# A change to a kernel

A Trainium2 kernel in Tile for eight cores. Each change is traced through the code before it is run; then its result is given, and at the end why.

## The inputs

From the reference program:

~~~python
kernel_name = 'mk_adj_resnorm_d4_adj_512_a15b75'
~~~

The reference program's inputs, by name, type and shape, before any split over the cores:

~~~text
x: bfloat16 [128, 128, 512]
adj: bfloat16 [128, 128]
L0_gnn_b: bfloat16 [128]
L1_gnn_Wq: bfloat16 [512, 512]
L1_gnn_bq: bfloat16 [512]
L1_gnn_Wk: bfloat16 [512, 512]
L1_gnn_bk: bfloat16 [512]
L1_gnn_Wv: bfloat16 [512, 512]
L1_gnn_bv: bfloat16 [512]
L1_gnn_Wo: bfloat16 [512, 512]
L1_gnn_bo: bfloat16 [512]
L2_gnn_W: bfloat16 [512, 512]
L2_gnn_a: bfloat16 [1024, 1]
L2_gnn_beta: bfloat16 [1]
L3_gnn_weight: bfloat16 [512, 512]
L3_gnn_bias: bfloat16 [512]
~~~

## The kernel

This version passes the check below. Lines that stand in the diff are not repeated here, as marked.

~~~python
# ... lines 1 to 3 stand in the diff
F32 = mybir.dt.float32
ACTF = mybir.ActivationFunctionType
# ... lines 6 to 52 stand in the diff
        o("t1", "DVE", 840, ["t0"], fr="S")
        o("g0", "POOL", 1000, ["t0"])
        o("g1", "POOL", 1000, ["t1", "g0"])
        o("e0", "ACT", 525, ["g0"])
        o("e1", "ACT", 525, ["g1"])
        o("pt", "PE", 2 * M, ["e0", "e1"], al="PT")
        o("pc", "ACT", 910, ["pt"], fr="PT")
        o("av", "PE", 300, ["pc", "vc"], al="AV")
        o("n0", "DVE", 430, ["av"])
        o("n1", "DVE", 430, ["av", "n0"], fr="AV")
# ... lines 63 to 140 stand in the diff
        t = heapq.heappop(ev)
        while ev and ev[0] == t:
            heapq.heappop(ev)
        for k in [k for k in bankfree if k[0] <= t]:
            banks += k[1]
            bankfree.remove(k)
        for e in ready:
            if free[e] > t:
                continue
            best = None
            for n, r in ready[e].items():
                if r > t:
                    continue
                x = ops[n]
                if x["al"]:
                    wd = width.get(x["al"], 1)
                    late = x["al"] in ("Z2", "SP", "EP", "AT", "GT", "U", "YT", "Z4", "OT", "AV", "PT")
                    if banks - wd < (0 if late else RES):
                        continue
                if best is None or pri[n] < pri[best]:
                    best = n
            if best is None:
                continue
            n = best
            x = ops[n]
            del ready[e][n]
            f = t + x["d"]
            free[e] = f
            end[n] = f
            out.append((t, n))
            left -= 1
            heapq.heappush(ev, f)
            if x["al"]:
                banks -= width.get(x["al"], 1)
            if x["fr"]:
                bankfree.append((f + lat, width.get(x["fr"], 1)))
                heapq.heappush(ev, f + lat)
            for s in succ[n]:
# ... lines 179 to 185 stand in the diff
def input_shard_spec():
    return {"x": (("core_a", "core_b", "hbm"), None, None)}
def kernel(tc, ins, outs):
    nc = tc.nc
    out = outs[0]
    v, a, pe, g = nc.vector, nc.scalar, nc.tensor, nc.gpsimd
    x = ins["x"]
    with (
        tc.sbuf_pool(name="const", bufs=1) as cp,
        tc.sbuf_pool(name="work", bufs=4) as wp,
        tc.sbuf_pool(name="mid", bufs=3) as mp,
        tc.tile_pool(name="land", bufs=1, space=bass.MemoryType.DRAM) as lp,
        tc.psum_pool(name="ps", bufs=8) as pp,
    ):
# ... lines 200 to 276 stand in the diff
            d[name] = pool.tile(shape, dt, name=name)
            return d[name]
        def f_a(b):
            D[b]["A"] = bank([128, 512], F32)
            pe.matmul(D[b]["A"][:], lhsT=adjT[:], rhs=xall[:, b, :], start=True, stop=True)
        def f_am(b):
            v.reduce_max(amax[:, b : b + 1], D[b]["A"][:], AX.X)
        def f_b1(b):
            st = wp.tile([128, 6], F32, name="st1")
# ... lines 286 to 301 stand in the diff
            pt = D[b]["xt"] = bank([128, 8, 128], BF)
# ... lines 303 to 333 stand in the diff
                    pr = slice(hf * 64, hf * 64 + 64)
                    pe.matmul(d["S"][hf][:, hp, :], lhsT=qT[pr, hp, ns], rhs=kT[pr, hp, ns], start=True, stop=True)
            w(d, "nmx", [128, 2, 4], F32)
            w(d, "Sm", [128, 2, 4, 128], F32, mp)
            w(d, "P", [128, 2, 4, 128], BF, mp)
        def f_t(b, hf):
            d = D[b]
            for hp in range(4):
                v.tensor_tensor_reduce(d["Sm"][:, hf, hp, :], d["S"][hf][:, hp, :], mask[:], -1.0, 3.0e38, ALU.add, ALU.min, d["nmx"][:, hf, hp : hp + 1])
        def f_g(b, hf):
            d = D[b]
            g.tensor_tensor(d["Sm"][:, hf], d["nmx"][:, hf].unsqueeze(2).to_broadcast([128, 4, 128]), d["Sm"][:, hf], ALU.subtract)
        def f_e(b, hf):
            d = D[b]
            a.activation(d["P"][:, hf], d["Sm"][:, hf], ACTF.Exp)
        def f_pt(b):
            d = D[b]
            d["pt"] = bank([128, 8, 128], BF)
            for hf in range(2):
                for hp in range(4):
                    pe.transpose(d["pt"][:, hf * 4 + hp, :], d["P"][:, hf, hp, :], ident[:])
        def f_pc(b):
            d = D[b]
            a.copy(w(d, "PT", [128, 8, 128], BF, mp)[:], d["pt"][:])
        def f_av(b):
            d = D[b]
            d["po"] = [bank([128, 4, 65], F32) for _ in range(2)]
            for hf in range(2):
                for hp in range(4):
                    pe.matmul(d["po"][hf][:, hp, :], lhsT=d["PT"][:, hf * 4 + hp, :], rhs=vbs[b % 3][:, 2 * hp + hf, :], start=True, stop=True)
            w(d, "o", [128, 4, 2, 64], BF, mp)
        def f_n(b, hf):
            d = D[b]
            po = d["po"][hf]
            rsum = wp.tile([128, 4, 1], F32, name="rsum")
            v.reciprocal(rsum[:], po[:, :, 64:65])
            v.tensor_tensor(d["o"][:, :, hf, :], po[:, :, 0:64], rsum[:].to_broadcast([128, 4, 64]), ALU.mult)
        def f_ot(b):
            d = D[b]
            d["ot"] = bank([128, 8, 128], BF)
            for c in range(4):
                pe.transpose(d["ot"][:, c, :], d["o"][:, c].rearrange("p h e -> p (h e)"), ident[:])
        def f_oc(b):
            d = D[b]
            a.copy(w(d, "oT", [128, 4, 128], BF, mp)[:], d["ot"][:, 0:4, :])
        def f_wo(b):
            d = D[b]
            z = d["z2"] = bank([128, 512], F32)
            for c in range(4):
                pe.matmul(z[:], lhsT=d["oT"][:, c, :], rhs=W["o"][:, c, :], start=(c == 0), stop=False)
# ... lines 384 to 394 stand in the diff
            v.bn_stats(st[:], src)
            mv = w(d, f"mv{i}", [128, 2], F32)
            v.bn_aggr(mv[:], st[:])
            v.tensor_scalar(mv[:, 1:2], mv[:, 1:2], EPS, None, ALU.add)
        def rstd(d, i, shift):
            rs = w(d, f"rs{i}", [128, 1], F32)
            g.tensor_tensor(rs[:], d[f"mv{i}"][:, 1:2], mhalf[:, 0:1], ALU.pow)
            if shift:
                g.tensor_scalar(w(d, f"nm{i}", [128, 1], F32)[:], d[f"mv{i}"][:, 0:1], rs[:, 0:1], -1.0, ALU.mult, ALU.mult)
        def f_b2(b):
            stats(D[b], D[b]["z2"][:], 2)
        def f_s2(b):
            d = D[b]
            v.scalar_tensor_tensor(w(d, "s2", [128, 2], F32)[:], nswa[:], d["mv2"][:, 0:1], d["sp"][:], ALU.mult, ALU.add)
        def f_r2(b):
            rstd(D[b], 2, True)
        def f_x2(b):
            d = D[b]
            a.activation(w(d, "x2", [128, 512])[:], d["z2"][:], ACTF.Identity, bias=d["nm2"][:, 0:1], scale=d["rs2"][:, 0:1])
# ... lines 414 to 420 stand in the diff
            pe.matmul(d["ep"][:], lhsT=ones[:], rhs=d["dg"][:], start=True, stop=True)
        def f_y(b):
            d = D[b]
            a.activation(w(d, "y", [128, 128], F32)[:], d["ep"][:], ACTF.Identity, bias=d["s1"][:, 0:1], scale=1.0)
        def f_ee(b):
            d = D[b]
            e = wp.tile([128, 128], F32, name="e")
            v.scalar_tensor_tensor(e[:], d["y"][:], 0.2, d["y"][:], ALU.mult, ALU.max)
            w(d, "em", [128, 128], F32)
            w(d, "mx2", [128, 1], F32)
            v.tensor_tensor_reduce(d["em"][:], e[:], adjf[:], 1.0, -3.0e38, ALU.mult, ALU.max, d["mx2"][:])
            v.tensor_scalar(d["mx2"][:], d["mx2"][:], -1.0, None, ALU.mult)
        def f_p2(b):
            d = D[b]
            a.activation(w(d, "P2", [128, 128])[:], d["em"][:], ACTF.Exp, bias=d["mx2"][:, 0:1], scale=1.0, accum_out=w(d, "sm2", [128, 1], F32)[:])
        def f_d2(b):
            d = D[b]
            v.reciprocal(d["sm2"][:], d["sm2"][:])
            v.tensor_scalar(w(d, "dg2", [128, 128])[:], ident[:], d["sm2"][:, 0:1], None, ALU.mult)
        def f_at(b):
            d = D[b]
            d["at"] = bank([128, 128], F32)
            pe.matmul(d["at"][:], lhsT=d["P2"][:], rhs=d["dg2"][:], start=True, stop=True)
        def f_ab(b):
            d = D[b]
            v.tensor_tensor(w(d, "attB", [128, 128])[:], d["at"][:], identb[:], ALU.add)
        def f_gt(b):
            d = D[b]
            d["gt"] = bank([128, 4, 128], F32)
            for c in range(4):
                pe.matmul(d["gt"][:, c, :], lhsT=d["x2"][:, c * 128 : c * 128 + 128], rhs=d["attB"][:], start=True, stop=True)
        def f_gc(b):
            d = D[b]
            a.copy(w(d, "gT", [128, 4, 128], BF, mp)[:], d["gt"][:])
        def f_u(b):
            d = D[b]
            d["u"] = bank([128, 512], F32)
            for c in range(4):
                pe.matmul(d["u"][:], lhsT=d["gT"][:, c, :], rhs=W["w"][:, c, :], start=(c == 0), stop=(c == 3))
        def f_tt(b):
            d = D[b]
            a.activation(w(d, "t", [128, 512], BF, mp)[:], d["u"][:], ACTF.Exp)
# ... lines 463 to 471 stand in the diff
            rstd(D[b], 3, False)
        def f_x3(b):
            d = D[b]
            v.tensor_scalar(w(d, "x3", [128, 512], BF, mp)[:], d["z3"][:], d["mv3"][:, 0:1], d["rs3"][:, 0:1], ALU.subtract, ALU.mult)
        def f_3b(b):
            d = D[b]
            g.tensor_tensor(w(d, "x3b", [128, 512], BF, mp)[:], d["x3"][:], b3_bc[:], ALU.add)
        def f_yt(b):
            d = D[b]
            d["yt"] = bank([128, 4, 128], F32)
            for c in range(4):
                pe.matmul(d["yt"][:, c, :], lhsT=d["x3"][:, c * 128 : c * 128 + 128], rhs=nadjT[:], start=True, stop=True)
        def f_yc(b):
            d = D[b]
            a.copy(w(d, "yT", [128, 4, 128], BF, mp)[:], d["yt"][:])
        def f_z4(b):
            d = D[b]
            z = d["z4"] = bank([128, 512], F32)
            for c in range(4):
                pe.matmul(z[:], lhsT=d["yT"][:, c, :], rhs=W["g"][:, c, :], start=(c == 0), stop=False)
            pe.matmul(z[:], lhsT=ident[:], rhs=d["x3b"][:], start=False, stop=True)
        def f_b4(b):
            stats(D[b], D[b]["z4"][:], 4)
        def f_r4(b):
            rstd(D[b], 4, True)
# ... lines 497 to 518 stand in the diff
        X1 = {"x1": f_x1, "xt": f_xt, "xc": f_xc}
# ... lines 520 to 527 stand in the diff
        deg = cp.tile([128, 1], F32, name="deg")
        dpos = cp.tile([128, 1], F32, name="dpos")
        dinv = cp.tile([128, 1], F32, name="dinv")
        adjd = wp.tile([128, 128], F32, name="y")
# ... lines 532 to 582 stand in the diff
~~~

## The check

Each version is built for the chip and then run in the instruction-level simulator with its race detector on. The run must end, and the outputs must be finite and agree with the reference within bounds. A version can fail by a data race, a semaphore race, a deadlock, NaN or inf, wrong values, a read of memory that it has not written, or a refusal by the build. The simulator fills memory that was never written with NaN and refuses most reads of bytes that still belong to an earlier tile. Tile gives a tile its slot at its first write; tiles of one tag take their slots in the order in which the code first writes them, while other ready work may be reordered; a deadlock over slots is found when the kernel is built. The race detector takes semaphore waits and drains, with what follows from them, as order. Queue order serves between TensorE's matmuls and transposes, except in the row-tile case below; on another engine it does not order a compute instruction's write after an earlier compute instruction's read, whatever the distance. It also counts as data races, when nothing orders them, two engines on one PSUM bank and 32-partition quadrant, reads included; two matmuls from different row tiles of one tiling mode into one bank and quadrant; and two Pool instructions in which different Q7 cores both read or both write the same 16 partitions, the cores being counted from each operand's start partition. A wait on an engine's compute instruction covers its earlier compute instructions. Most reads of SBUF or PSUM bytes last written under another tensor's name are refused, padding included.

## Change 1, to the kernel above

~~~diff
--- before.py
+++ after.py
@@ -1,3 +1,5 @@
+import functools
+import heapq
 from concourse import bass, mybir
 from concourse.masks import make_identity
 BF = mybir.dt.bfloat16
@@ -6,47 +8,75 @@
 ALU = mybir.AluOpType
 AX = mybir.AxisListType
 NB = 16
-NS = 4
 EPS = 1e-5
 URGENCY = {
-    "z4": 10400, "kc": -12000, "t1": 8500, "a": 700, "e": -3400, "oc": 7000, "u": -4500, "r3": -700,
-    "at": -600, "b1": 5000, "qc": 1000, "n1": -13000, "pc": -6900, "ab": -2300, "r4": 11000, "3b": 7600,
-    "b4": -200, "xb": 9100, "q": 3000, "x2": 12300, "e0": -2500, "d2": 2500, "cf": -3000, "z3": 3300,
-    "f": -2200, "p2": 8500, "snd": -5100, "gc": -10600, "t": 13800, "y": -14000, "m": 5800, "ep": -13500,
-    "cst": 2800, "e1": -2200, "xc": -9200, "dg": -10800, "pt": 1700, "xt": -10700, "yt": 1200, "rf": -2400,
-    "yc": -9200, "g0": -6500, "vc": 3300, "x1": -8600, "r2": 5000, "g1": -3600, "b3": 0, "b2": 2300,
-    "am": -3100, "k": -2300, "t0": 2000, "sc": 0, "av": 200, "x3": -6500, "n0": -10000, "wo": -500,
-    "s2": -500, "gt": -1000, "ot": 100,
+    "bm": 14400, "w": 700, "sm": -17800, "am": -4800, "r2": 20300, "snd": -5100, "k2": 9500, "bd": 16900,
+    "g0": 17100, "ep": -1000, "n1": 100, "sp": 1600, "n0": 3700, "wc1": -5200, "kc": -1800, "opn": 15600,
+    "k3": -5000, "sd": 4300, "x2": 10700, "cf": -17300, "k4": -1800, "e0": -6400, "rf": 7800, "t": 1800,
+    "t1": -9400, "vc": 3500, "p2": -20100, "k5": -16700, "wo": -3700, "s1": -10900, "yt": 0, "x3": -10600,
+    "r3": -14600, "xc": -1100, "oc0": -8800, "f": -14600, "k1": 2100, "wc0": -1400, "z3": -16600, "xb": 17100,
+    "pc": 3900, "b1": 6100, "gc": -2200, "x1": -600, "ot": 300, "ot0": 7500, "ab": -8000, "v": 14400,
+    "3b": -3400, "oc": 5800, "s2": -1000, "od": -12600, "om": 14000, "ot1": 1700, "wd": -13200, "g1": 4900,
+    "dg": 800, "m": -13600, "xt": 0, "oc1": -900, "a": -100, "yc": 16100, "u": -600, "qc": 10200,
+    "pt": 7000, "r4": 5000, "d2": 1300, "t0": 1000, "z4": -1200, "b4": -15800, "b3": -3400, "b2": -1800,
+    "wm": 300, "e": 300, "y": -900, "sc": 800, "at": -1500, "wt1": 1300, "k": -200, "e1": 400,
+    "q": -200, "gt": 1900, "av": 200, "wt0": 600,
 }
-def plan(NB, T=9500, RES=3, LOOK=3, XA=(4500, 9500, 16000, 17500), jitter=None, lat=200, same=70, S=1.0, WARM=0):
-    M = int(262 * S)
+GROUPS = ((0, 1), (1, 1), (2, 2), (4, 4), (8, 4), (12, 4))
+GROUP = [(gi, b - s) for gi, (s, n) in enumerate(GROUPS) for b in range(s, s + n)]
+ROUNDS = ((0, 5), (5, 5), (10, 6))
+IN_DRAM = (4, 9, 10, 11)
+def plan(NB, T, RES, jitter, lat=200, same=70, M=262):
     ops = {}
-    def op(n, e, d, deps=(), al=None, fr=None, rel=0):
-        ops[n] = dict(e=e, d=d, deps=list(deps), al=al, fr=fr, rel=rel)
+    def op(n, e, d, deps=(), al=None, fr=None, rel=0, lag=()):
+        ops[n] = dict(e=e, d=d, deps=list(deps), al=al, fr=fr, rel=rel, lag=dict(lag))
     def use(tile, b, n, writer, *readers):
         if b >= n:
             ops[writer, b]["deps"] += [(r, b - n) for r in readers]
+    XA = (4200, 4600, 9000, 12500, 17500, 20500)
+    WA = {"q": 6200, "k": 7900, "v": 10600, "w": 14100, "o": 15800, "g": 19000}
+    op("k1", "DVE", 350, rel=6000)
+    op("k2", "POOL", 505, ["k1"])
+    op("k3", "DVE", 250, ["k2"])
+    op("k4", "PE", 450, ["k3"], al="C")
+    op("k5", "DVE", 450, ["k4"], fr="C")
+    for c in "wo":
+        for h in "01":
+            op(c + "t" + h, "PE", 2 * M, [], al="C" + c + h, rel=WA[c])
+            op(c + "c" + h, "ACT", 910, [c + "t" + h], fr="C" + c + h)
+        op(c + "m", "PE", 450, [c + "c0", c + "c1"] + (["wd"] if c == "o" else []), al="C" + c)
+        op(c + "d", "DVE", 80, [c + "m"], fr="C" + c)
+    op("bm", "PE", 4 * M, [], al="Cb", rel=WA["o"])
+    op("bd", "DVE", 610, ["bm"], fr="Cb")
+    op("sm", "PE", 350, ["od"], al="Cs")
+    op("sd", "DVE", 150, ["sm"], fr="Cs")
+    for n in list(ops):
+        ops[n, 0] = ops.pop(n)
+        ops[n, 0]["deps"] = [(d, 0) for d in ops[n, 0]["deps"]]
+    for k, (s, n) in enumerate(ROUNDS):
+        op(("opn", k), "POOL", 150)
     for b in range(NB):
-        gi, i = divmod(b, 4)
+        gi, i = GROUP[b]
+        gs, gn = GROUPS[gi]
         o = lambda n, e, d, deps=(), **k: op((n, b), e, d, [x if isinstance(x, tuple) else (x, b) for x in deps], **k)
         o("a", "PE", M, al="A", rel=XA[gi])
         o("am", "DVE", 600, ["a"], fr="A")
         o("b1", "DVE", 680, ["am"], rel=XA[gi])
-        if i == 3:
-            o("cf", "DVE", 300, [("am", b - k) for k in range(4)] + [("b1", b - k) for k in range(4)])
+        if i == gn - 1:
+            bs = range(gs, gs + gn)
+            o("cf", "DVE", 250, [(n, c) for n in ("am", "b1") for c in bs])
             o("rf", "POOL", 800, ["cf"])
-        o("x1", "DVE", 325, [("rf", 4 * gi + 3)])
+        o("x1", "DVE", 325, [("rf", gs + gn - 1)])
         o("xt", "PE", M, ["x1"], al="XT")
         o("xc", "ACT", 480, ["xt"], fr="XT")
-        o("xb", "POOL", 1110, ["x1", ("cst", 0)])
-        if i == 3:
+        o("xb", "POOL", 1110, ["x1", ("bd", 0)])
+        if i == gn - 1:
+            dep = [("xc", c) for c in bs]
             for oc in range(4):
-                dep = [("xc", 4 * gi + k) for k in range(4)]
-                op(("q", gi, oc), "PE", 4 * M, dep, al="Q")
-                op(("qc", gi, oc), "ACT", 575, [("q", gi, oc)], fr="Q")
-                op(("k", gi, oc), "PE", 4 * M, dep, al="K")
-                op(("kc", gi, oc), "ACT", 575, [("k", gi, oc)], fr="K")
-        o("v", "PE", 4 * M, ["xc"], al="V")
+                for n in "qk":
+                    op((n, gi, oc), "PE", gn * M, dep, al=n, rel=WA[n])
+                    op((n + "c", gi, oc), "ACT", 150 + 107 * gn, [(n, gi, oc)], fr=n)
+        o("v", "PE", 4 * M, ["xc"], al="V", rel=WA["v"])
         o("vc", "ACT", 480, ["v"], fr="V")
         o("sc", "PE", 3 * M, [(n, gi, oc) for n in ("qc", "kc") for oc in range(4)], al="S")
         o("t0", "DVE", 840, ["sc"])
@@ -63,78 +93,80 @@
         o("ot", "PE", M, ["n0", "n1"], al="OT")
         o("oc", "ACT", 480, ["ot"], fr="OT")
         o("wo", "PE", 5 * M, ["oc", "xb"], al="Z2")
-        o("sp", "PE", 250, ["oc", ("cst", 0)], al="SP")
+        o("sp", "PE", 250, ["oc", ("wd", 0), ("od", 0), ("sd", 0)], al="SP")
         o("b2", "DVE", 750, ["wo"])
-        o("s2", "DVE", 75, ["b2", "sp"], fr="SP")
+        o("s2", "DVE", 135, ["b2", "sp"], fr="SP")
         o("r2", "POOL", 840, ["b2"])
         o("x2", "ACT", 670, ["r2"], fr="Z2")
-        o("dg", "DVE", 240, ["s2", "r2"])
+        o("dg", "DVE", 225, ["s2", "r2"])
+        o("s1", "POOL", 235, ["s2", "r2"])
         o("ep", "PE", 70, ["dg"], al="EP")
-        o("y", "ACT", 255, ["ep"], fr="EP")
+        o("y", "ACT", 255, ["ep", "s1"], fr="EP")
         o("e", "DVE", 495, ["y"])
         o("p2", "ACT", 390, ["e"])
         o("d2", "DVE", 240, ["p2"])
         o("at", "PE", 70, ["d2"], al="AT")
-        o("ab", "DVE", 205, ["at"], fr="AT")
+        o("ab", "DVE", 205, ["at", ("k5", 0)], fr="AT")
         o("gt", "PE", M, ["ab", "x2"], al="GT")
         o("gc", "ACT", 480, ["gt"], fr="GT")
         o("u", "PE", 4 * M, ["gc"], al="U")
         o("t", "ACT", 480, ["u"])
-        o("m", "DVE", 605, ["u"])
-        o("z3", "DVE", 605, ["m", "t"], fr="U")
+        o("m", "DVE", 605, ["u", "t"], fr="U")
+        o("w", "DVE", 205, ["t"])
+        o("z3", "POOL", 1110, ["m", "w"])
         o("b3", "DVE", 750, ["z3"])
         o("r3", "POOL", 505, ["b3"])
         o("x3", "DVE", 330, ["r3"])
         o("3b", "POOL", 1110, ["x3"])
-        o("yt", "PE", M, ["x3"], al="YT")
+        o("yt", "PE", M, ["x3", ("k5", 0)], al="YT")
         o("yc", "ACT", 480, ["yt"], fr="YT")
         o("z4", "PE", 5 * M, ["yc", "3b"], al="Z4")
         o("b4", "DVE", 750, ["z4"])
         o("r4", "POOL", 840, ["b4"])
         o("f", "ACT", 670, ["r4"], fr="Z4")
-        o("snd", "POOL", 100, ["f"])
+        o("snd", "POOL", 150, ["f"])
+        o("bc", "DMA", 2950, ["snd"], lag={("snd", b): 400})
+        o("ou", "DMA", 6350 if b in IN_DRAM else 3200, ["bc"], lag={("bc", b): 1400})
         for n, w, *r in (
             (3, "t0", "g1", "e1"), (3, "e0", "pt"), (3, "pc", "av"), (3, "vc", "av"), (3, "n0", "ot"), (3, "oc", "wo", "sp"),
-            (4, "xb", "wo"), (4, "x2", "m", "gt"), (4, "dg", "ep"), (4, "y", "e"), (4, "e", "p2"), (4, "p2", "at"), (4, "d2", "at"),
-            (4, "ab", "gt"), (3, "gc", "u"), (3, "t", "z3"), (3, "m", "z3"), (3, "z3", "x3"), (3, "x3", "3b", "yt"),
+            (4, "xb", "wo"), (4, "x2", "m", "gt"), (4, "dg", "ep"), (4, "s1", "y"), (4, "y", "e"), (4, "e", "p2"), (4, "p2", "at"), (4, "d2", "at"),
+            (4, "ab", "gt"), (3, "gc", "u"), (3, "t", "w"), (3, "w", "z3"), (3, "m", "z3"), (3, "z3", "x3"), (3, "x3", "3b", "yt"),
             (3, "3b", "z4"), (3, "yc", "z4"), (4, "f", "snd"),
         ):
             use(None, b, n, w, *r)
-    op(("cst", 0), "PE", 2500, [], rel=17000)
+    for k, (s, n) in enumerate(ROUNDS):
+        for b in range(s, s + n):
+            ops["snd", b]["deps"].append(("opn", k))
+            ops["snd", b]["lag"]["opn", k] = 2500
+            if b > s:
+                ops["snd", b]["deps"].append(("snd", b - 1))
+        if k:
+            late = [("bc", s - 1)] + [("ou", b) for b in range(s) if b not in IN_DRAM]
+            ops["opn", k]["deps"] += late
+            ops["opn", k]["lag"] = {d: 2200 for d in late}
     width = {"S": 2, "AV": 2}
     succ = {n: [] for n in ops}
     for n, x in ops.items():
         for d in x["deps"]:
             succ[d].append(n)
-    import functools
     @functools.lru_cache(None)
     def rest(n):
         x = ops[n]
-        if n[0] == "snd":
+        if n[0] == "ou":
             return n[1] * T
-        return min((rest(s) - (lat if ops[s]["e"] != x["e"] else same) for s in succ[n]), default=10**9) - x["d"]
-    for n in reversed(list(ops)):
-        pass
-    import sys
-    sys.setrecursionlimit(100000)
-    pri = {n: rest(n) + (jitter(n) if jitter else 0) for n in ops}
+        return min((rest(s) - (ops[s]["lag"].get(n) or (lat if ops[s]["e"] != x["e"] else same)) for s in succ[n]), default=10**9) - x["d"]
+    pri = {n: rest(n) + jitter.get(n[0], 0) for n in ops}
     indeg = {n: len(x["deps"]) for n, x in ops.items()}
-    ready = {e: {} for e in ("PE", "DVE", "ACT", "POOL")}
+    ready = {e: {} for e in ("PE", "DVE", "ACT", "POOL", "DMA")}
     end = {}
     for n, x in ops.items():
         if not x["deps"]:
             ready[x["e"]][n] = x["rel"]
     free = {e: 0 for e in ready}
     banks, bankfree = 8, []
-    hold = {}
-    t = 0
     out = []
-    done_batches = 0
-    import heapq
     ev = [0] + sorted({x["rel"] for x in ops.values()})
     left = len(ops)
-    oldest = 0
-    fin = set()
     while left:
         if not ev:
             return None
@@ -179,7 +211,7 @@
                 indeg[s] -= 1
                 if indeg[s] == 0:
                     y = ops[s]
-                    r = max([y["rel"]] + [end[d] + (lat if ops[d]["e"] != y["e"] else same) for d in y["deps"]])
+                    r = max([y["rel"]] + [end[d] + (y["lag"].get(d) or (lat if ops[d]["e"] != y["e"] else same)) for d in y["deps"]])
                     ready[y["e"]][s] = r
                     heapq.heappush(ev, r)
     return max(end.values()), out, end
@@ -200,77 +232,87 @@
         ov = out[:, :, :].rearrange("(r s) n f -> r s n f", r=8)
         def bank(shape, dt):
             return pp.tile(shape, dt, name="bank")
+        b0 = cp.tile([128, 1], BF, name="b0")
+        g.dma_start(out=b0[:], in_=ins["L0_gnn_b"][:].rearrange("(p o) -> p o", o=1))
         adjn = cp.tile([128, 128], BF, name="adjn")
-        a.dma_start(out=adjn[:], in_=ins["adj"][:, :])
-        colb = cp.tile([25, 128], BF, name="colb")
+        nc.sync.dma_start(out=adjn[:], in_=ins["adj"][:, :])
+        colb = cp.tile([24, 128], BF, name="colb")
         for i, key in enumerate(("L1_gnn_bq", "L1_gnn_bk", "L1_gnn_bv", "L1_gnn_bo")):
             a.dma_start(out=colb[4 * i : 4 * i + 4, :], in_=ins[key][:].rearrange("(c p) -> c p", p=128))
         a.dma_start(out=colb[16:24, :], in_=ins["L2_gnn_a"][:, :].rearrange("(c p) o -> c (p o)", p=128))
-        a.dma_start(out=colb[24:25, :], in_=ins["L0_gnn_b"][:].rearrange("(c p) -> c p", p=128))
         xall = cp.tile([128, NB, 512], BF, name="xall")
         W = {}
         for nm in "qkvowg":
             W[nm] = cp.tile([128, 4, 512], BF, name=f"W{nm}")
-        def loadx(t):
-            nc.sync.dma_start(
-                out=xall[:, 4 * t : 4 * t + 4, :],
-                in_=x[4 * t : 4 * t + 4].rearrange("b n f -> n b f"),
-            )
+        def loadx(gi):
+            s, n = GROUPS[gi]
+            nc.sync.dma_start(out=xall[:, s : s + n, :], in_=x[s : s + n].rearrange("b n f -> n b f"))
         def loadw(nm, key):
             nc.sync.dma_start(out=W[nm][:], in_=ins[key][:, :].rearrange("(c p) f -> p c f", p=128))
         loadx(0)
+        loadx(1)
         loadw("q", "L1_gnn_Wq")
         loadw("k", "L1_gnn_Wk")
-        loadx(1)
+        loadx(2)
         loadw("v", "L1_gnn_Wv")
+        loadx(3)
         loadw("w", "L2_gnn_W")
         loadw("o", "L1_gnn_Wo")
-        loadx(2)
-        loadx(3)
+        loadx(4)
         loadw("g", "L3_gnn_weight")
+        loadx(5)
+        ident = cp.tile([128, 128], BF, name="ident")
+        make_identity(nc, ident[:])
         bo_bc = cp.tile([128, 512], BF, name="bo_bc")
         g.dma_start(out=bo_bc[:], in_=ins["L1_gnn_bo"][:].partition_broadcast(128))
         b3_bc = cp.tile([128, 512], BF, name="b3_bc")
         g.dma_start(out=b3_bc[:], in_=ins["L3_gnn_bias"][:].partition_broadcast(128))
         beta = cp.tile([128, 1], BF, name="beta")
         g.dma_start(out=beta[:], in_=ins["L2_gnn_beta"][:].partition_broadcast(128))
-        ident = cp.tile([128, 128], BF, name="ident")
-        make_identity(nc, ident[:])
-        identf = cp.tile([128, 128], F32, name="identf")
-        v.tensor_copy(identf[:], ident[:])
         ones = cp.tile([128, 128], BF, name="ones")
         v.memset(ones[:], 1.0)
         mhalf = cp.tile([128, NB], F32, name="mhalf")
         v.memset(mhalf[:], -0.5)
+        vbs = [cp.tile([128, 8, 65], BF, name=f"vb{i}") for i in range(3)]
+        for vb in vbs:
+            v.memset(vb[:, :, 64:65], 1.0)
         adjT = cp.tile([128, 128], BF, name="adjT")
         pt = bank([128, 8, 128], BF)
         pe.transpose(pt[:, 0, :], adjn[:], ident[:])
         v.tensor_copy(adjT[:], pt[:, 0, :])
         adjf = cp.tile([128, 128], F32, name="adjf")
-        v.tensor_copy(adjf[:], adjn[:])
+        g.tensor_copy(adjf[:], adjn[:])
         mask = cp.tile([128, 128], F32, name="mask")
-        v.tensor_scalar(mask[:], adjf[:], -1.0, 1.0, ALU.mult, ALU.add)
-        v.tensor_scalar(mask[:], mask[:], -1e9, None, ALU.mult)
-        cb = cp.tile([128, 25], F32, name="cb")
+        g.tensor_scalar(mask[:], adjf[:], -1.0, 1.0, ALU.mult, ALU.add)
+        g.tensor_scalar(mask[:], mask[:], -1e9, None, ALU.mult)
+        identf = cp.tile([128, 128], F32, name="identf")
+        g.tensor_copy(identf[:], ident[:])
+        b0f = cp.tile([128, 1], F32, name="b0f")
+        v.tensor_copy(b0f[:], b0[:])
+        cb = cp.tile([128, 24], F32, name="cb")
         pt = bank([128, 8, 128], BF)
-        pe.transpose(pt[:, 0, 0:25], colb[0:25, :], ident[0:25, 0:25])
-        v.tensor_copy(cb[:], pt[:, 0, 0:25])
+        pe.transpose(pt[:, 0, 0:24], colb[0:24, :], ident[0:24, 0:24])
+        a.copy(cb[:], pt[:, 0, 0:24])
+        cbb = cp.tile([128, 24], BF, name="cbb")
+        a.copy(cbb[:], cb[:])
         bq8 = cp.tile([128, 4], F32, name="bq8")
-        v.tensor_scalar(bq8[:], cb[:, 0:4], 0.125, None, ALU.mult)
+        a.mul(bq8[:], cb[:, 0:4], 0.125)
         acol = cp.tile([128, 4, 2], BF, name="acol")
-        v.tensor_copy(acol[:], cb[:, 16:24].rearrange("p (k c) -> p c k", k=2))
-        land = [lp.tile([8, 128, 512], BF, name=f"land{b}", addr_space="Local") for b in range(NB - NS)]
-        land += [cp.tile([128, 8, 512], BF, name=f"every{b}") for b in range(NS)]
+        a.copy(acol[:], cb[:, 16:24].rearrange("p (k c) -> p c k", k=2))
+        dram = [lp.tile([8, 128, 512], BF, name=f"land{i}", addr_space="Local") for i in range(len(IN_DRAM))]
+        sbuf = [cp.tile([128, 8, 512], BF, name=f"every{i}") for i in range(4)]
+        at_hand = [b for b in range(NB) if b not in IN_DRAM]
+        def land(b):
+            if b in IN_DRAM:
+                return dram[IN_DRAM.index(b)][:]
+            return sbuf[at_hand.index(b) % 4][:]
         mv1 = cp.tile([128, NB, 2], F32, name="mv1")
         amax = cp.tile([128, NB], F32, name="amax")
         c1 = cp.tile([128, NB], F32, name="c1")
         rs1 = cp.tile([128, NB], F32, name="rs1")
-        xT = [cp.tile([128, 4, 4, 128], BF, name=f"xT{i}") for i in range(4)]
-        vbs = [cp.tile([128, 8, 65], BF, name=f"vb{i}") for i in range(3)]
-        for vb in vbs:
-            v.memset(vb[:, :, 64:65], 1.0)
-        qTs = [cp.tile([128, 4, 512], BF, name=f"qT{i}") for i in range(4)]
-        kTs = [cp.tile([128, 4, 512], BF, name=f"kT{i}") for i in range(4)]
+        xT = [cp.tile([128, 4, n, 128], BF, name=f"xT{i}") for i, (_, n) in enumerate(GROUPS)]
+        qTs = [cp.tile([128, 4, n * 128], BF, name=f"qT{i}") for i, (_, n) in enumerate(GROUPS)]
+        kTs = [cp.tile([128, 4, n * 128], BF, name=f"kT{i}") for i, (_, n) in enumerate(GROUPS)]
         D = [dict() for _ in range(NB)]
         K = {}
         def w(d, name, shape, dt=BF, pool=wp):
@@ -286,16 +328,20 @@
             v.bn_stats(st[:], xall[:, b, :])
             v.bn_aggr(mv1[:, b, :], st[:])
         def f_cf(b):
-            bs = slice(b - 3, b + 1)
+            s = GROUPS[GROUP[b][0]][0]
+            bs = slice(s, b + 1)
             r0 = wp.tile([128, 4], F32, name="r0")
-            v.tensor_scalar(r0[:], amax[:, bs], cb[:, 24:25], 0.0, ALU.add, ALU.max)
+            r0 = r0[:, 0 : b + 1 - s]
+            v.tensor_scalar(r0, amax[:, bs], b0f[:, 0:1], 0.0, ALU.add, ALU.max)
             m1 = wp.tile([128, 4], F32, name="m1")
-            v.tensor_tensor(m1[:], mv1[:, bs, 0], r0[:], ALU.add)
-            v.tensor_tensor(c1[:, bs], m1[:], r0[:], ALU.subtract)
+            m1 = m1[:, 0 : b + 1 - s]
+            v.tensor_tensor(m1, mv1[:, bs, 0], r0, ALU.add)
+            v.tensor_tensor(c1[:, bs], m1, r0, ALU.subtract)
         def f_rf(b):
-            bs = slice(b - 3, b + 1)
+            s = GROUPS[GROUP[b][0]][0]
+            bs = slice(s, b + 1)
             g.tensor_scalar(rs1[:, bs], mv1[:, bs, 1], EPS, None, ALU.add)
-            g.tensor_tensor(rs1[:, bs], rs1[:, bs], mhalf[:, 0:4], ALU.pow)
+            g.tensor_tensor(rs1[:, bs], rs1[:, bs], mhalf[:, 0 : b + 1 - s], ALU.pow)
         def f_x1(b):
             v.tensor_scalar(xall[:, b, :], xall[:, b, :], c1[:, b : b + 1], rs1[:, b : b + 1], ALU.subtract, ALU.mult)
         def f_xt(b):
@@ -303,31 +349,34 @@
             for c in range(4):
                 pe.transpose(pt[:, c, :], xall[:, b, c * 128 : c * 128 + 128], ident[:])
         def f_xc(b):
-            a.copy(xT[b // 4][:, :, b % 4, :], D[b]["xt"][:, 0:4, :])
+            gi, i = GROUP[b]
+            a.copy(xT[gi][:, :, i, :], D[b]["xt"][:, 0:4, :])
         def f_xb(b):
             g.tensor_tensor(w(D[b], "x1b", [128, 512])[:], xall[:, b, :], boe[:], ALU.add)
         def f_q(gi, oc):
-            ps = K["q", gi, oc] = bank([128, 512], F32)
+            ps = K["q", gi, oc] = bank([128, GROUPS[gi][1] * 128], F32)
             for c in range(4):
                 pe.matmul(ps[:], lhsT=W["q"][:, c, oc * 128 : oc * 128 + 128], rhs=xT[gi][:, c, :, :], start=(c == 0), stop=(c == 3))
         def f_qc(gi, oc):
             a.activation(qTs[gi][:, oc, :], K["q", gi, oc][:], ACTF.Identity, bias=bq8[:, oc : oc + 1], scale=0.125)
         def f_k(gi, oc):
-            ps = K["k", gi, oc] = bank([128, 512], F32)
+            ps = K["k", gi, oc] = bank([128, GROUPS[gi][1] * 128], F32)
             for c in range(4):
                 pe.matmul(ps[:], lhsT=W["k"][:, c, oc * 128 : oc * 128 + 128], rhs=xT[gi][:, c, :, :], start=(c == 0), stop=(c == 3))
         def f_kc(gi, oc):
             a.activation(kTs[gi][:, oc, :], K["k", gi, oc][:], ACTF.Identity, bias=cb[:, 4 + oc : 5 + oc], scale=1.0)
         def f_v(b):
             ps = D[b]["pv"] = bank([128, 512], F32)
-            for c in range(4):
-                pe.matmul(ps[:], lhsT=xT[b // 4][:, c, b % 4, :], rhs=W["v"][:, c, :], start=(c == 0), stop=(c == 3))
+            gi, i = GROUP[b]
+            for c in range(4):
+                pe.matmul(ps[:], lhsT=xT[gi][:, c, i, :], rhs=W["v"][:, c, :], start=(c == 0), stop=(c == 3))
         def f_vc(b):
             a.copy(vbs[b % 3][:, :, 0:64], D[b]["pv"][:].rearrange("p (h e) -> p h e", h=8))
         def f_sc(b):
             d = D[b]
-            qT, kT = qTs[b // 4], kTs[b // 4]
-            ns = slice((b % 4) * 128, (b % 4) * 128 + 128)
+            gi, i = GROUP[b]
+            qT, kT = qTs[gi], kTs[gi]
+            ns = slice(i * 128, i * 128 + 128)
             d["S"] = [bank([128, 4, 128], F32) for _ in range(2)]
             for hp in range(4):
                 for hf in range(2):
@@ -384,11 +433,12 @@
             pe.matmul(z[:], lhsT=ident[:], rhs=d["x1b"][:], start=False, stop=True)
         def f_sp(b):
             d = D[b]
+            gi, i = GROUP[b]
             sp = d["sp"] = bank([128, 2], F32)
             for c in range(4):
                 pe.matmul(sp[:], lhsT=d["oT"][:, c, :], rhs=wowab[:, c, :], start=(c == 0), stop=False)
             for c in range(4):
-                pe.matmul(sp[:], lhsT=xT[b // 4][:, c, b % 4, :], rhs=wab[:, c, :], start=False, stop=False)
+                pe.matmul(sp[:], lhsT=xT[gi][:, c, i, :], rhs=wab[:, c, :], start=False, stop=False)
             pe.matmul(sp[:], lhsT=ones[:], rhs=csab[:], start=False, stop=True)
         def stats(d, src, i):
             st = wp.tile([128, 6], F32, name=f"st{i}")
@@ -414,7 +464,9 @@
         def f_dg(b):
             d = D[b]
             v.tensor_scalar(w(d, "dg", [128, 128])[:], ident[:], d["s2"][:, 1:2], d["rs2"][:, 0:1], ALU.mult, ALU.mult)
-            v.tensor_scalar(w(d, "s1", [128, 1], F32)[:], d["s2"][:, 0:1], d["rs2"][:, 0:1], None, ALU.mult)
+        def f_s1(b):
+            d = D[b]
+            g.tensor_tensor(w(d, "s1", [128, 1], F32)[:], d["s2"][:, 0:1], d["rs2"][:, 0:1], ALU.mult)
         def f_ep(b):
             d = D[b]
             d["ep"] = bank([128, 128], F32)
@@ -463,9 +515,12 @@
         def f_m(b):
             d = D[b]
             v.scalar_tensor_tensor(w(d, "m", [128, 512], BF, mp)[:], d["u"][:], 0.0, d["x2"][:], ALU.max, ALU.add)
+        def f_w(b):
+            d = D[b]
+            v.tensor_scalar(w(d, "w_", [128, 512], BF, mp)[:], d["t"][:], 1.0, -1.0, ALU.min, ALU.add)
         def f_z3(b):
             d = D[b]
-            v.scalar_tensor_tensor(w(d, "z3", [128, 512], BF, mp)[:], d["t"][:], 1.0, d["m"][:], ALU.min, ALU.add)
+            g.tensor_tensor(w(d, "z3", [128, 512], BF, mp)[:], d["w_"][:], d["m"][:], ALU.add)
         def f_b3(b):
             stats(D[b], D[b]["z3"][:], 3)
         def f_r3(b):
@@ -497,22 +552,29 @@
         def f_f(b):
             d = D[b]
             a.activation(w(d, "fin", [128, 512])[:], d["z4"][:], ACTF.Identity, bias=d["nm4"][:, 0:1], scale=d["rs4"][:, 0:1])
+        def f_opn(k):
+            if k:
+                K["cm"].__exit__(None, None, None)
+            s, n = ROUNDS[k]
+            K["cm"] = tc.collective(replica_groups=[list(range(8))], shared_outs=[land(b) for b in range(s, s + n)], sems=n)
+            K["cc"] = K["cm"].__enter__(), s
         def f_snd(b):
-            d = D[b]
-            dst = land[b][:]
-            inc = cc.remote_dma_broadcast_einops(dst.rearrange("r p f -> p r f") if b < NB - NS else dst, d["fin"][:], remote_sem=cc.sems[b], repeat="R p f -> S p R f")
-            cc.wait_inc(cc.sems[b], inc, acquire=[dst])
-            nc.sync.dma_start(out=ov[:, b] if b < NB - NS else ov[:, b].rearrange("r n f -> n r f"), in_=dst)
-            d.clear()
+            cc, s = K["cc"]
+            dst = land(b)
+            spread = dst.rearrange("r p f -> p r f") if b in IN_DRAM else dst
+            inc = cc.remote_dma_broadcast_einops(spread, D[b]["fin"][:], remote_sem=cc.sems[b - s], repeat="R p f -> S p R f")
+            cc.wait_inc(cc.sems[b - s], inc, acquire=[dst])
+            nc.sync.dma_start(out=ov[:, b] if b in IN_DRAM else ov[:, b].rearrange("r n f -> n r f"), in_=dst)
+            D[b].clear()
         def half(f, hf):
             return lambda b: f(b, hf)
         CHAIN = {
             "xb": f_xb, "v": f_v, "vc": f_vc, "sc": f_sc, "t0": half(f_t, 0), "t1": half(f_t, 1),
             "g0": half(f_g, 0), "g1": half(f_g, 1), "e0": half(f_e, 0), "e1": half(f_e, 1),
             "pt": f_pt, "pc": f_pc, "av": f_av, "n0": half(f_n, 0), "n1": half(f_n, 1), "ot": f_ot, "oc": f_oc,
-            "wo": f_wo, "sp": f_sp, "b2": f_b2, "s2": f_s2, "r2": f_r2, "x2": f_x2, "dg": f_dg, "ep": f_ep,
+            "wo": f_wo, "sp": f_sp, "b2": f_b2, "s2": f_s2, "r2": f_r2, "x2": f_x2, "dg": f_dg, "s1": f_s1, "ep": f_ep,
             "y": f_y, "e": f_ee, "p2": f_p2, "d2": f_d2, "at": f_at, "ab": f_ab, "gt": f_gt, "gc": f_gc,
-            "u": f_u, "t": f_tt, "m": f_m, "z3": f_z3, "b3": f_b3, "r3": f_r3, "x3": f_x3, "3b": f_3b,
+            "u": f_u, "t": f_tt, "m": f_m, "w": f_w, "z3": f_z3, "b3": f_b3, "r3": f_r3, "x3": f_x3, "3b": f_3b,
             "yt": f_yt, "yc": f_yc, "z4": f_z4, "b4": f_b4, "r4": f_r4, "f": f_f, "snd": f_snd,
         }
         LN1 = {"a": f_a, "am": f_am, "b1": f_b1}
@@ -520,8 +582,6 @@
         QK = {"q": f_q, "qc": f_qc, "k": f_k, "kc": f_kc}
         wab = cp.tile([128, 4, 2], BF, name="wab")
         wowab = cp.tile([128, 4, 2], BF, name="wowab")
-        bvb = mp.tile([128, 4, 128], BF, name="o")
-        bob = mp.tile([128, 4, 128], BF, name="oT")
         boe = cp.tile([128, 512], BF, name="boe")
         csab = cp.tile([128, 2], BF, name="csab")
         nswa = cp.tile([128, 2], F32, name="nswa")
@@ -532,51 +592,67 @@
         nadjT = cp.tile([128, 128], BF, name="nadjT")
         betaf = cp.tile([128, 1], F32, name="betaf")
         identb = cp.tile([128, 128], F32, name="identb")
-        def constants():
-            for nm, src, dst in (("w", acol, wab), ("o", wab, wowab)):
-                WT = mp.tile([128, 4, 4, 128], BF, name="Sm")
-                for hf in range(2):
-                    pt = bank([128, 8, 128], BF)
-                    for k in range(8):
-                        c, fc = divmod(hf * 8 + k, 4)
-                        pe.transpose(pt[:, k, :], W[nm][:, c, fc * 128 : fc * 128 + 128], ident[:])
-                    a.copy(WT[:, 2 * hf : 2 * hf + 2], pt[:].rearrange("p (c f) n -> p c f n", c=2))
-                sp = bank([128, 512], F32)
-                for c in range(4):
-                    for fc in range(4):
-                        pe.matmul(sp[:, 2 * c : 2 * c + 2], lhsT=WT[:, c, fc, :], rhs=src[:, fc, :], start=(fc == 0), stop=(fc == 3))
-                v.tensor_copy(dst[:], sp[:, 0:8].rearrange("p (c k) -> p c k", k=2))
-            for c in range(4):
-                v.tensor_scalar(bvb[:, c, :], ones[:], cb[:, 8 + c : 9 + c], None, ALU.mult)
-                v.tensor_scalar(bob[:, c, :], ones[:], cb[:, 12 + c : 13 + c], None, ALU.mult)
-            ps = bank([128, 512], F32)
-            for c in range(4):
-                pe.matmul(ps[:], lhsT=bvb[:, c, :], rhs=W["o"][:, c, :], start=(c == 0), stop=(c == 3))
-            v.tensor_tensor(boe[:], ps[:], bo_bc[:], ALU.add)
-            sp = bank([128, 512], F32)
-            for c in range(4):
-                pe.matmul(sp[:, 0:2], lhsT=bvb[:, c, :], rhs=wowab[:, c, :], start=(c == 0), stop=False)
-            for c in range(4):
-                pe.matmul(sp[:, 0:2], lhsT=bob[:, c, :], rhs=wab[:, c, :], start=False, stop=(c == 3))
-            v.tensor_scalar(csab[:], sp[:, 0:2], 1.0 / 128, None, ALU.mult)
-            sp = bank([128, 512], F32)
-            for c in range(4):
-                pe.matmul(sp[:, 0:2], lhsT=ones[:], rhs=wab[:, c, :], start=(c == 0), stop=(c == 3))
-            v.tensor_scalar(nswa[:], sp[:, 0:2], -1.0, None, ALU.mult)
+        def f_wt(nm, hf):
+            if ("WT", nm) not in K:
+                K["WT", nm] = mp.tile([128, 4, 4, 128], BF, name="Sm")
+            pt = K["wt", nm, hf] = bank([128, 8, 128], BF)
+            for k in range(8):
+                c, fc = divmod(hf * 8 + k, 4)
+                pe.transpose(pt[:, k, :], W[nm][:, c, fc * 128 : fc * 128 + 128], ident[:])
+        def f_wc(nm, hf):
+            a.copy(K["WT", nm][:, 2 * hf : 2 * hf + 2], K["wt", nm, hf][:].rearrange("p (c f) n -> p c f n", c=2))
+        def f_wm(nm, src):
+            sp = K["wm", nm] = bank([128, 8], F32)
+            for c in range(4):
+                for fc in range(4):
+                    pe.matmul(sp[:, 2 * c : 2 * c + 2], lhsT=K["WT", nm][:, c, fc, :], rhs=src[:, fc, :], start=(fc == 0), stop=(fc == 3))
+        def f_wd(nm, dst):
+            v.tensor_copy(dst[:], K["wm", nm][:].rearrange("p (c k) -> p c k", k=2))
+        def f_bm():
+            ps = K["bm"] = bank([128, 512], F32)
+            for c in range(4):
+                pe.matmul(ps[:], lhsT=cbb[:, 8 + c : 9 + c].to_broadcast([128, 128]), rhs=W["o"][:, c, :], start=(c == 0), stop=(c == 3))
+        def f_bd():
+            v.tensor_tensor(boe[:], K["bm"][:], bo_bc[:], ALU.add)
+        def f_sm():
+            sp = K["sm"] = bank([128, 4], F32)
+            for c in range(4):
+                pe.matmul(sp[:, 0:2], lhsT=cbb[:, 8 + c : 9 + c].to_broadcast([128, 128]), rhs=wowab[:, c, :], start=(c == 0), stop=False)
+            for c in range(4):
+                pe.matmul(sp[:, 0:2], lhsT=cbb[:, 12 + c : 13 + c].to_broadcast([128, 128]), rhs=wab[:, c, :], start=False, stop=(c == 3))
+            for c in range(4):
+                pe.matmul(sp[:, 2:4], lhsT=ones[:], rhs=wab[:, c, :], start=(c == 0), stop=(c == 3))
+        def f_sd():
+            v.tensor_scalar(csab[:], K["sm"][:, 0:2], 1.0 / 128, None, ALU.mult)
+            v.tensor_scalar(nswa[:], K["sm"][:, 2:4], -1.0, None, ALU.mult)
+        def f_k1():
             v.reduce_sum(deg[:], adjf[:], AX.X)
             v.tensor_scalar(dpos[:], deg[:], 0.0, None, ALU.is_gt)
             v.tensor_scalar(dinv[:], deg[:], 1e-37, None, ALU.max)
+        def f_k2():
             g.tensor_tensor(dinv[:], dinv[:], mhalf[:, 0:1], ALU.pow)
+        def f_k3():
             v.tensor_tensor(dinv[:], dinv[:], dpos[:], ALU.mult)
             v.tensor_scalar(adjd[:], adjf[:], dinv[:, 0:1], None, ALU.mult)
-            sp = bank([128, 512], F32)
-            pe.transpose(sp[:, 0:128], adjd[:], identf[:])
-            v.tensor_scalar(nadjT[:], sp[:, 0:128], dinv[:, 0:1], None, ALU.mult)
+        def f_k4():
+            K["k4"] = bank([128, 128], F32)
+            pe.transpose(K["k4"][:], adjd[:], identf[:])
+        def f_k5():
+            v.tensor_scalar(nadjT[:], K["k4"][:], dinv[:, 0:1], None, ALU.mult)
             v.tensor_copy(betaf[:], beta[:])
             v.tensor_scalar(identb[:], identf[:], betaf[:, 0:1], None, ALU.mult)
-        OPS = {**CHAIN, **LN1, **X1, **QK, "cf": f_cf, "rf": f_rf, "cst": lambda _: constants()}
-        _, prog, _ = plan(NB, T=6250, RES=0, jitter=lambda n: URGENCY.get(n[0], 0))
-        with tc.collective(replica_groups=[list(range(8))], shared_outs=[l[:] for l in land], sems=NB) as cc:
-            with tc.manual_schedule(engines={mybir.EngineType.PE, mybir.EngineType.DVE, mybir.EngineType.Activation, mybir.EngineType.Pool}):
-                for _, (n, *args) in prog:
+        OPS = {**CHAIN, **LN1, **X1, **QK, "cf": f_cf, "rf": f_rf, "opn": f_opn}
+        for n, f in {"k1": f_k1, "k2": f_k2, "k3": f_k3, "k4": f_k4, "k5": f_k5, "bm": f_bm, "bd": f_bd, "sm": f_sm, "sd": f_sd}.items():
+            OPS[n] = lambda _, f=f: f()
+        for nm, src, dst in (("w", acol, wab), ("o", wab, wowab)):
+            for hf in range(2):
+                OPS[f"{nm}t{hf}"] = lambda _, nm=nm, hf=hf: f_wt(nm, hf)
+                OPS[f"{nm}c{hf}"] = lambda _, nm=nm, hf=hf: f_wc(nm, hf)
+            OPS[nm + "m"] = lambda _, nm=nm, src=src: f_wm(nm, src)
+            OPS[nm + "d"] = lambda _, nm=nm, dst=dst: f_wd(nm, dst)
+        _, steps, _ = plan(NB, 8750, 0, URGENCY)
+        with tc.manual_schedule(engines={mybir.EngineType.PE, mybir.EngineType.DVE, mybir.EngineType.Activation, mybir.EngineType.Pool}):
+            for _, (n, *args) in steps:
+                if n in OPS:
                     OPS[n](*args)
+        K["cm"].__exit__(None, None, None)
~~~

### Trace

1. The hunks in order.
 - Imports move to the top. `URGENCY` is retuned. `GROUPS`, `ROUNDS` and `IN_DRAM` are new.
 - `plan` gets new ops (`k1`..`k5`, `wt`/`wc`/`wm`/`wd`, `bm`, `sm`, `opn`, `s1`, `w`), lags, and a DMA pseudo engine.
 - Loads: `b0` by its own DMA, `colb` 25 to 24 rows, x in six groups.
 - Setup: some copies move to Pool and ScalarE; `b0f` and `cbb` are new. Landing buffers become four DRAM tiles and four reused `every` tiles.
 - `xT`, `qTs` and `kTs` are sized per group; `f_cf`, `f_rf`, `f_q`, `f_v`, `f_sc` and `f_sp` index by group.
 - `f_s1` moves to Pool. `f_w` adds tag `w_` in `mp`, and `f_z3` moves to Pool.
 - `f_opn` and `f_snd` use three collectives instead of one.
 - `constants()` splits into steps, and `bvb` and `bob` go.

2. Groups. `GROUPS` is (0,1),(1,1),(2,2),(4,4),(8,4),(12,4), so `GROUP[0]=(0,0)`, `GROUP[3]=(2,1)`, `GROUP[15]=(5,3)`. `xT[2]` is [128,4,2,128]; `rhs=xT[gi][:, c, :, :]` gives 256 columns and the output is `bank([128, 256])`. `qTs[2][:, oc, :]` is 256 wide. For b=3, `ns` is 128:256, inside it. For b=15, 384:512. `XA` has six entries. Shapes agree.

3. `f_cf(b)` runs at the last member. For b=0, `bs` is 0:1 and `r0` is cut to one column; for b=15, 12:16 and four columns. All columns read are written first. `mhalf[:, 0 : b + 1 - s]` is at most four of 16. Closed.

4. Is `b0f` the same vector as the old column 24? The old row 24 was `(c p)` with c=1, transposed to one value per partition; `b0` is loaded `(p o)` with o=1. It is the same 128 values. `v.tensor_copy(b0f[:], b0[:])` stands before the first `f_cf`. The lower `colb` transpose reads 24 rows, all loaded (16 plus 8).

5. Does the ELU split change values? Before: min(t,1)+m. After: `w_` = min(t,1)-1, `z3` = `w_`+m. The result differs by a constant, and `f_x3` subtracts the mean from `mv3`, so layer norm removes it. `g.tensor_tensor` reads and writes only SBUF. `f_s1` reads `s2` and `rs2`, both SBUF, so Pool's lack of a PSUM port does not matter.

6. Constants in PSUM. In `f_sm`, `sp[:, 0:2]` runs start to stop over eight matmuls, then `sp[:, 2:4]` starts. The Trainium skill's PSUM page says a first matmul clears written-bits over the bank, not data; the first group has ended, so its sums stay. `f_wm` groups likewise finish one after another. `cbb[:, 8 + c : 9 + c].to_broadcast([128, 128])` is a stationary operand with step 0; it replaces a product of ones and the same column. The biases were bf16, so `cbb` loses nothing. The order `wm`, `wd`, `om`, `od`, `sm`, `sd` is held by the plan's deps, and `sp` depends on `wd`, `od` and `sd`.

7. Slots of tag `Sm`. `K["WT", nm]` is 4*4*128*2 = 4096 bytes, equal to `Sm` (2*4*128*4). Two extra tiles join three slots, while `use` guards only `t0` against batch b-3. Could `oc0` sit before `e1` of an early batch on ScalarE? The release times are 14100 for `w` and 15800 for `o`, while batches 0 and 1 enter at 4200 and 4600, so their softmax should be done or nearly so. A cycle is possible but not shown by the printed lines.

8. Landing buffers. `at_hand` is 0,1,2,3,5,6,7,8,12,13,14,15, so slots are 0..3 for batches 0..3, again for 5..8, again for 12..15. Round 0 holds 0..4, round 1 holds 5..9, round 2 holds 10..15: no slot occurs twice in one round. Batches 4, 9, 10, 11 get separate DRAM tiles. Could a peer overwrite `every0` while the output DMA of batch 0 reads it? `f_opn(1)` exits the old collective and enters one whose `shared_outs` name `land(5)`, so the reuse is declared to Tile; the handshake itself is not printed. `b - s` runs 0..4, 0..4, 0..5 against `sems=n` of 5, 5, 6. `opn` depends on the earlier sends' end, so `K["cc"]` is right for each `snd`.

9. Space per partition. The growth is `w_` at 3*1024 plus small tiles. Is there room? The sum is formed with each tile padded to 32 bytes.
 - `const`, large: `xall` 16384, W 24576, `every` 32768, `xT`, `qT`, `kT` 16384 each: 122880.
 - `const`, rest: `adjn`, `colb`, `ident`, `ones`, `adjT`, `nadjT` 1536; `bo_bc`, `b3_bc`, `boe` 3072; `adjf`, `mask`, `identf`, `identb` 2048; `vb` 3*1056 = 3168; `mv1` 128; `mhalf`, `amax`, `c1`, `rs1` 256; `cb` 96; `cbb` 64; thirteen 32-byte tiles 416. That is 10784, so 133664 in all.
 - `mp`: `Sm` 4096, `P` and `PT` 4096, and ten tags of 1024 (`o`, `oT`, `gT`, `t`, `m`, `w_`, `z3`, `x3`, `x3b`, `yT`): 18432, times 3 is 55296.
 - `wp`: `x1b`, `x2`, `fin` 3072; `dg`, `dg2`, `P2`, `attB` 1024; `y`, `e`, `em` 1536; twenty 32-byte tags (`st1`, `r0`, `m1`, `nmx`, `rsum`, `sm2`, `mx2`, `s2`, `s1`, and `st`, `mv`, `rs` of 2, 3, 4, and `nm2`, `nm4`) 640: 6272, times 4 is 25088.
 - Total 214048.

10. The limit. The Trainium skill's SBUF page gives 224 KiB active less 16 KiB of descriptor scratch, about 208 KiB or 212992 bytes. The sum is 1056 over. The old version lacks `w_` (3072), `cbb` (64), `b0` and `b0f` (64) and has a `cb` of 128: 210880, which fits by 2112, in line with its passing. The growth of 3168 exceeds that margin. Unpadded, the small tiles would save nearly 2 KiB and the kernel would fit, so the finding hangs on the padding.

11. Weighing. Indices, values, PSUM groups and landing slots hold on the printed lines; the slot order of `Sm` and the collective's handshake are less certain but later. The space overrun does not depend on the schedule and is met first, when the pools are placed. The forecast is a refusal by the build for lack of SBUF, with real doubt because the margin is about 1 KiB.

Verdict before the run: the build refuses it (chance of passing: 46 in 100).

### Result

The version was refused by the build.

~~~text
ValueError: Not enough space for pool "mid" with 54 kb per partition, max_allocated=0 in MemoryType.SB. There was 52.8125 kb per partition left
Pool allocated at kernel.py:248
~~~

## Trying a fix

Steps 9 and 10 found this: pool "mid" asks 54 kb, its 55296 bytes; 52.8125 kb, or 54080, remain. The shortfall is 1216 bytes, 160 more than step 10's 1056. A repair must free that; folding `e` into `em` frees 2048 without touching `w_` or the plan.

~~~diff
--- before.py
+++ after.py
@@ -477,9 +477,8 @@
         def f_ee(b):
             d = D[b]
-            e = wp.tile([128, 128], F32, name="e")
-            v.scalar_tensor_tensor(e[:], d["y"][:], 0.2, d["y"][:], ALU.mult, ALU.max)
             w(d, "em", [128, 128], F32)
+            v.scalar_tensor_tensor(d["em"][:], d["y"][:], 0.2, d["y"][:], ALU.mult, ALU.max)
             w(d, "mx2", [128, 1], F32)
-            v.tensor_tensor_reduce(d["em"][:], e[:], adjf[:], 1.0, -3.0e38, ALU.mult, ALU.max, d["mx2"][:])
+            v.tensor_tensor_reduce(d["em"][:], d["em"][:], adjf[:], 1.0, -3.0e38, ALU.mult, ALU.max, d["mx2"][:])
             v.tensor_scalar(d["mx2"][:], d["mx2"][:], -1.0, None, ALU.mult)
         def f_p2(b):
~~~

Pool "work" loses four tiles of 512 bytes, so 56128 bytes remain for 55296, a margin of 832. The in-place reduce reads and writes the same elements, and the plan's guard of `e` by `p2` already covers `em`. The order of steps is unchanged. What remains open is what the refusal hid: the `Sm` slots shared with the `WT` tiles, and the reused `every` buffers across collectives. Chance of passing: 66 in 100.

The patched version passed the check.

The run confirms that 2048 bytes freed in "work" make "mid" fit, and that the hidden `Sm` slots and reused `every` buffers pass too; the patched version was not run on a chip. The patch cures the fault and keeps every part of the change. Its only new order is that the first instruction of `f_ee` now writes `em`, so it too waits for the last use of that slot, the `p2` four batches before, which the plan already places earlier. It gives up only the separate copy in `e`. Writing `z3` over `w_`, with the plan's guard moved to `x3`, would free 3072, untried.

## Why change 1 failed

Each tag of a pool takes `bufs` slots, and a pool must fit in what the pools placed before it left. The first half comes from the code, `tc.sbuf_pool(name="mid", bufs=3) as mp`, and from Tile's allocation; the second from the message. Before the change nothing but spare room protected these lines: without `w_` and the new small constants, the same count still fits.

On a chip. The build refuses this version, so no program exists and nothing reaches a chip.

The trace in hindsight. The forecast was right, by the right cause. Steps 9 and 10 decided it: their sum for "mid" is exact.

Step 10 is off by 160 bytes: it says "The sum is 1056 over", where the message gives 1216. Its "fits by 2112" for the old version rests on the same count and limit, so it is open to the same error. The printed tiles of "const" and "work" recount to 133664 + 25088 = 158752, which would leave 54240 of 212992. The other 160 bytes are in no printed line, and nothing shown says where they go.

The doubt about padding is settled by count: without it the small tiles would save 1980 bytes, more than the shortfall. The patched version keeps the `Sm` slots of step 7 and the collective handshake of step 8, which the trace left open, so the check accepts both.

To carry over. When a change adds a new tag to an SBUF pool in a nearly full kernel, multiply its padded bytes by `bufs` and add up every pool, small tiles included, against what is left per partition.
